# Rounded high-half copies for the LSTM state moved from GpSimd to VectorE, and the remaining GpSimd copies rewritten as multiplies by a constant one

A Trainium2 kernel in raw Bass, reviewed for correctness before it was run.

## The reference

~~~python
import numpy as np
import jax
import jax.numpy as jnp
def _softmax(x, axis=-1):
    return jax.nn.softmax(x, axis=axis)
def _gelu(x):
    return jax.nn.gelu(x, approximate=True)
def _silu(x):
    return jax.nn.silu(x)
def _sigmoid(x):
    return jax.nn.sigmoid(x)
def _layernorm(x, axis=-1, eps=1e-05):
    m = jnp.mean(x, axis=axis, keepdims=True)
    v = jnp.var(x, axis=axis, keepdims=True)
    return (x - m) / jnp.sqrt(v + eps)
def _scatter_add(tgt, idx, src, axis=0):
    return tgt.at[idx].add(src)
def _segment_sum(src, seg, n):
    return jax.ops.segment_sum(src, seg, n)
kernel_name = 'mk_adj_resnorm_d2_adj_r2_0dbd99'
def setup_inputs(seed: int=0):
    np.random.seed(seed)
    _w = jnp.asarray
    def _rec_inputs():
        import jax
        import jax.numpy as jnp
        _gk = jax.random.key(seed)
        x = -0.000125 + 0.9999 * jax.random.normal(jax.random.fold_in(_gk, 1), (128, 128, 128), jnp.float32)
        _w = (1.0 + jnp.arange(128, dtype=jnp.float32)) ** (-0.5)
        _w = _w / _w.mean()
        _pij = jnp.clip(0.0625 * _w[:, None] * _w[None, :], 0.0, 1.0)
        _a = jax.random.uniform(jax.random.fold_in(_gk, 2), (128, 128)) < _pij
        _a = jnp.logical_or(_a, jnp.swapaxes(_a, -1, -2))
        _a = jnp.logical_or(_a, jnp.eye(128, dtype=bool))
        _af = _a.astype(jnp.float32)
        _af = _af * jax.random.uniform(jax.random.fold_in(_gk, 3), (128, 128), jnp.float32, 0.05, 0.000488281)
        adj = _af
        return (x, adj)
    x, adj = _rec_inputs()
    def _L0_gnn_setup():
        import jax, jax.numpy as jnp
        import numpy as np
        B, T, D, H = (64, 1024, 128, 128)
        MAX_SKIP = 4
        def _lstm_last(Wih, Whh, bih, bhh, xs):
            N, _, Hd = xs.shape
            bias = bih + bhh
            def step(carry, x_t):
                h, c = carry
                g = x_t @ Wih.T + h @ Whh.T + bias
                i, f, gg, o = jnp.split(g, 4, axis=-1)
                c = jax.nn.sigmoid(f) * c + jax.nn.sigmoid(i) * jnp.tanh(gg)
                h = jax.nn.sigmoid(o) * jnp.tanh(c)
                return ((h, c), None)
            init = (jnp.zeros((N, Hd), xs.dtype), jnp.zeros((N, Hd), xs.dtype))
            (h_last, _), _ = jax.lax.scan(step, init, jnp.swapaxes(xs, 0, 1))
            return h_last
        key = jax.random.key(seed)
        ks = jax.random.split(key, 8)
        s = 0.05
        x = jax.random.normal(ks[0], (B, T, D), jnp.float32)
        adj = jax.random.uniform(ks[1], (T, T), jnp.float32) / T
        Wg0 = jax.random.normal(ks[2], (D, H), jnp.float32) * s
        bg0 = jnp.zeros((H,), jnp.float32)
        Wg1 = jax.random.normal(ks[3], (H, H), jnp.float32) * s
        bg1 = jnp.zeros((H,), jnp.float32)
        Wih = jax.random.normal(ks[4], (MAX_SKIP, 4 * H, H), jnp.float32) * s
        Whh = jax.random.normal(ks[5], (MAX_SKIP, 4 * H, H), jnp.float32) * s
        bih = jax.random.normal(ks[6], (MAX_SKIP, 4 * H), jnp.float32) * s
        bhh = jax.random.normal(ks[7], (MAX_SKIP, 4 * H), jnp.float32) * s
        return dict(x=x, adj=adj, Wg0=Wg0, bg0=bg0, Wg1=Wg1, bg1=bg1, Wih=Wih, Whh=Whh, bih=bih, bhh=bhh)
    _L0_gnn_all = _L0_gnn_setup()
    _L0_gnn_in = {k: v for k, v in _L0_gnn_all.items() if k in ('Wg0', 'bg0', 'Wg1', 'bg1', 'Wih', 'Whh', 'bih', 'bhh')}
    del _L0_gnn_all
    def _L1_gnn_setup():
        import jax, jax.numpy as jnp
        import numpy as np
        B, N, D, H = (4, 2048, 128, 128)
        key = jax.random.key(seed)
        ks = jax.random.split(key, 10)
        base_features = jax.random.normal(ks[0], (B, N, D), dtype=jnp.float32)
        pc = (jax.random.uniform(ks[1], (N, N)) < 8.0 / N).astype(jnp.float32)
        pc = pc * (1.0 - jnp.eye(N, dtype=jnp.float32))
        neighbor_mask = jnp.clip(pc + pc.T + jnp.eye(N, dtype=jnp.float32), 0.0, 1.0)
        s = 1.0 / np.sqrt(D)
        Wq = jax.random.normal(ks[2], (D, H), dtype=jnp.float32) * s
        Wk = jax.random.normal(ks[3], (D, H), dtype=jnp.float32) * s
        Wv = jax.random.normal(ks[4], (D, H), dtype=jnp.float32) * s
        Wo = jax.random.normal(ks[5], (H, D), dtype=jnp.float32) * (1.0 / np.sqrt(H))
        bq = jnp.zeros((H,), jnp.float32)
        bk = jnp.zeros((H,), jnp.float32)
        bv = jnp.zeros((H,), jnp.float32)
        bo = jnp.zeros((D,), jnp.float32)
        alpha = jnp.asarray(2.0, jnp.float32)
        gamma = jnp.asarray(0.3, jnp.float32)
        return dict(base_features=base_features, neighbor_mask=neighbor_mask, parent_child_mask=pc, Wq=Wq, bq=bq, Wk=Wk, bk=bk, Wv=Wv, bv=bv, Wo=Wo, bo=bo, alpha=alpha, gamma=gamma)
    _L1_gnn_all = _L1_gnn_setup()
    _L1_gnn_in = {k: v for k, v in _L1_gnn_all.items() if k in ('Wq', 'bq', 'Wk', 'bk', 'Wv', 'bv', 'Wo', 'bo', 'alpha', 'gamma')}
    del _L1_gnn_all
    return {'x': x, 'adj': adj, 'L0_gnn_Wg0': _L0_gnn_in['Wg0'], 'L0_gnn_bg0': _L0_gnn_in['bg0'], 'L0_gnn_Wg1': _L0_gnn_in['Wg1'], 'L0_gnn_bg1': _L0_gnn_in['bg1'], 'L0_gnn_Wih': _L0_gnn_in['Wih'], 'L0_gnn_Whh': _L0_gnn_in['Whh'], 'L0_gnn_bih': _L0_gnn_in['bih'], 'L0_gnn_bhh': _L0_gnn_in['bhh'], 'L1_gnn_Wq': _L1_gnn_in['Wq'], 'L1_gnn_bq': _L1_gnn_in['bq'], 'L1_gnn_Wk': _L1_gnn_in['Wk'], 'L1_gnn_bk': _L1_gnn_in['bk'], 'L1_gnn_Wv': _L1_gnn_in['Wv'], 'L1_gnn_bv': _L1_gnn_in['bv'], 'L1_gnn_Wo': _L1_gnn_in['Wo'], 'L1_gnn_bo': _L1_gnn_in['bo'], 'L1_gnn_alpha': _L1_gnn_in['alpha'], 'L1_gnn_gamma': _L1_gnn_in['gamma']}
def reference(x, adj, L0_gnn_Wg0, L0_gnn_bg0, L0_gnn_Wg1, L0_gnn_bg1, L0_gnn_Wih, L0_gnn_Whh, L0_gnn_bih, L0_gnn_bhh, L1_gnn_Wq, L1_gnn_bq, L1_gnn_Wk, L1_gnn_bk, L1_gnn_Wv, L1_gnn_bv, L1_gnn_Wo, L1_gnn_bo, L1_gnn_alpha, L1_gnn_gamma):
    import jax
    import jax.numpy as jnp
    def _L0_gnn_ref(x, adj, Wg0, bg0, Wg1, bg1, Wih, Whh, bih, bhh):
        import jax, jax.numpy as jnp
        import numpy as np
        B, T, D, H = (64, 1024, 128, 128)
        MAX_SKIP = 4
        def _lstm_last(Wih, Whh, bih, bhh, xs):
            N, _, Hd = xs.shape
            bias = bih + bhh
            def step(carry, x_t):
                h, c = carry
                g = x_t @ Wih.T + h @ Whh.T + bias
                i, f, gg, o = jnp.split(g, 4, axis=-1)
                c = jax.nn.sigmoid(f) * c + jax.nn.sigmoid(i) * jnp.tanh(gg)
                h = jax.nn.sigmoid(o) * jnp.tanh(c)
                return ((h, c), None)
            init = (jnp.zeros((N, Hd), xs.dtype), jnp.zeros((N, Hd), xs.dtype))
            (h_last, _), _ = jax.lax.scan(step, init, jnp.swapaxes(xs, 0, 1))
            return h_last
        h = jax.nn.relu(jnp.einsum('ts,bsh->bth', adj, x @ Wg0 + bg0))
        h = jax.nn.relu(jnp.einsum('ts,bsh->bth', adj, h @ Wg1 + bg1))
        Bv, Tv, Hd = h.shape
        for p in range(1, MAX_SKIP + 1):
            nw = Tv // p
            wins = h[:, :nw * p, :].reshape(Bv * nw, p, Hd)
            last = _lstm_last(Wih[p - 1], Whh[p - 1], bih[p - 1], bhh[p - 1], wins)
            idx = jnp.arange(nw) * p + (p - 1)
            h = h.at[:, idx, :].set(last.reshape(Bv, nw, Hd))
        return h
    def _L1_gnn_ref(base_features, neighbor_mask, parent_child_mask, Wq, bq, Wk, bk, Wv, bv, Wo, bo, alpha, gamma):
        import jax, jax.numpy as jnp
        import numpy as np
        B, N, D, H = (4, 2048, 128, 128)
        x = base_features
        Q = x @ Wq + bq
        K = x @ Wk + bk
        V = x @ Wv + bv
        scale = 1.0 / jnp.sqrt(jnp.asarray(K.shape[-1], x.dtype))
        scores = jnp.einsum('bnh,bmh->bnm', Q, K) * scale
        scores = scores + parent_child_mask[None] * alpha
        scores = jnp.where(neighbor_mask[None] == 0, jnp.asarray(-1000000000.0, x.dtype), scores)
        attn = jax.nn.softmax(scores, axis=-1)
        attn_out = jnp.einsum('bnm,bmh->bnh', attn, V)
        refined = attn_out @ Wo + bo + x
        child_sum = jnp.einsum('nm,bmd->bnd', parent_child_mask, refined)
        is_parent = (parent_child_mask.sum(axis=1) > 0).astype(x.dtype)
        delta = gamma * (child_sum - refined)
        return refined + delta * is_parent[None, :, None]
    x = _layernorm(x + _L0_gnn_ref(x, adj, L0_gnn_Wg0, L0_gnn_bg0, L0_gnn_Wg1, L0_gnn_bg1, L0_gnn_Wih, L0_gnn_Whh, L0_gnn_bih, L0_gnn_bhh), axis=-1)
    x = _layernorm(x + _L1_gnn_ref(x, adj, adj, L1_gnn_Wq, L1_gnn_bq, L1_gnn_Wk, L1_gnn_bk, L1_gnn_Wv, L1_gnn_bv, L1_gnn_Wo, L1_gnn_bo, L1_gnn_alpha, L1_gnn_gamma), axis=-1)
    return x
_drawn_inputs = setup_inputs
def setup_inputs(seed=0):
    import zlib
    import numpy as np
    out = dict(_drawn_inputs(seed))
    spreads = {'L0_gnn_bg0': (0.0, 0.8),
     'L0_gnn_bg1': (0.0, 0.8),
     'L1_gnn_bq': (0.0, 0.578),
     'L1_gnn_bk': (0.0, 0.8),
     'L1_gnn_bv': (0.0, 0.1),
     'L1_gnn_bo': (0.0, 0.1)}
    factors = {'L0_gnn_Wg0': 8.0,
     'L0_gnn_Wg1': 8.0,
     'L0_gnn_Wih': 6.582,
     'L0_gnn_Whh': 8.0,
     'L0_gnn_bhh': 2.686}
    for name, (base, spread) in spreads.items():
        noise = np.random.default_rng([zlib.crc32(name.encode()), seed]).standard_normal(out[name].shape)
        drawn = base * np.exp(spread * noise) if base else spread * noise
        out[name] = jnp.asarray(drawn.astype(out[name].dtype))
    for name, factor in factors.items():
        out[name] = (out[name] * factor).astype(out[name].dtype)
    return out
~~~

## The kernel before

This version passed the check below.

Parts that the change does not touch are left out, as marked.

~~~python
from contextlib import ExitStack
import concourse.bass as bass
from concourse import mybir
F32 = mybir.dt.float32
F32R = mybir.dt.float32r
ALU = mybir.AluOpType
ACT = mybir.ActivationFunctionType
AX = mybir.AxisListType
NB, T, D = 128, 128, 128
GB, QB = 16, 4
NG, NQ = NB // GB, GB // QB
QW = QB * T
GW = GB * T
MAX_SKIP = 4
EPS = 1e-5
MASKED = -1e30
SCALE = float(D) ** -0.5
GI, GF, GG, GO = range(4)
STEPS = ([(1, c, 0) for c in range(4)]
         + [(2, c, s) for s in range(2) for c in range(2)]
         + [(3, c, s) for s in range(3) for c in range(2)]
         + [(4, 0, s) for s in range(4)])
NCHUNK = {1: 4, 2: 2, 3: 2, 4: 1}
NSTEP = len(STEPS)
NSPLIT = NSTEP - 1
GRAPH = ("AGG1", "PROJ1", "AGG2", "PROJ2")
ATTN = ("LN1", "XT", "KQ", "VAL", "ROW", "SCORE", "MIX", "OUT")
FILL = [
# ... lines 29 to 47 left out
ORDER = [job for slot in FILL for job in slot]
FIRST = [sum(len(s) for s in FILL[:k]) for k in range(NSTEP + 1)]
ACT_PARTS = {"AGG1": [("hi", 0)], "PROJ1": [("hi", 1)], "AGG2": [("hi", 0)], "PROJ2": [("hi", 1)],
             "XT": [("hi", 0)], "KQ": [("hi", 0)], "VAL": [("hi", 0)],
             "SCORE": [("exp", 1), ("hi", 3)], "MIX": [("hi", 0)]}
DVE_PARTS = {"AGG1": [("lo", 1)], "PROJ1": [("sum", 0), ("lo", 2)], "AGG2": [("lo", 1)],
# ... lines 54 to 56 left out
POOL_PARTS = {"LN1": [("norm", 0)], "KQ": [("split", 0)], "SCORE": [("norm", 2)],
              "OUT": [("norm", 0)]}
SP_PARTS = {"KQ": [("load", 0)], "OUT": [("store", 0)]}
# ... lines 60 to 67 left out
def graph_resnorm_kernel(nc, x, adj, Wg0, bg0, Wg1, bg1, Wih, Whh, bih, bhh,
                         Wq, bq, Wk, bk, Wv, bv, Wo, bo, alpha, gamma, out):
    with ExitStack() as ctx:
        def sb(name, cols, dt=F32, rows=128):
            return ctx.enter_context(nc.sbuf_tensor(name, [rows, cols], dt))
        def sem(name):
            return ctx.enter_context(nc.semaphore(name))
        def quad(ap):
            return ap.rearrange("p (b t) -> p b t", b=QB)
        def spread(ap):
            return ap.unsqueeze(1).to_broadcast([128, QB, 128])
        gate_bank = [ctx.enter_context(nc.psum_tensor(f"gate_bank{i}", [128, 512], F32)) for i in range(4)]
        side_bank = [ctx.enter_context(nc.psum_tensor(f"side_bank{i}", [128, 512], F32)) for i in range(4)]
        ident = sb("ident", 128)
        adjT = [sb(f"adjT_{h}", 128, F32R) for h in ("hi", "lo")]
        wg0 = [sb(f"wg0_{h}", 128, F32R) for h in ("hi", "lo")]
        wg1 = [sb(f"wg1_{h}", 128, F32R) for h in ("hi", "lo")]
        kq = [sb(f"kq_{h}", 128, F32R) for h in ("hi", "lo")]
        vo = [sb(f"vo_{h}", 128, F32R) for h in ("hi", "lo")]
        row = [sb(f"row_{h}", 2, F32R) for h in ("hi", "lo")]
        mixT = [sb(f"mixT_{h}", 128, F32R) for h in ("hi", "lo")]
        resT = [sb(f"resT_{h}", 128, F32R) for h in ("hi", "lo")]
        wih = [sb(f"wih_{h}", 16 * 128, F32R) for h in ("hi", "lo")]
        whh = [sb(f"whh_{h}", 12 * 128, F32R) for h in ("hi", "lo")]
        gate_bias = sb("gate_bias", 16)
        bias1 = sb("bias1", 128)
        bias2 = sb("bias2", 128)
        key_bias = sb("key_bias", 1)
        mask_bias = sb("mask_bias", 128)
        out_bias = sb("out_bias", 128)
        half = sb("half", 8)
        inv_d = sb("inv_d", 4)
        eps = sb("eps", 4)
        neg_half = sb("neg_half", 4)
        xg = sb("xg", GW)
        xs = [[sb(f"xs{n}_{h}", QW, F32R) for h in ("hi", "lo")] for n in range(2)]
        agg1 = [sb(f"agg1_{h}", QW, F32R) for h in ("hi", "lo")]
        sum1 = sb("sum1", QW)
        h1 = [sb(f"h1_{h}", QW, F32R) for h in ("hi", "lo")]
        agg2 = [sb(f"agg2_{h}", QW, F32R) for h in ("hi", "lo")]
        sum2 = sb("sum2", QW)
        h2 = [sb(f"h2_{h}", GW, F32R) for h in ("hi", "lo")]
        state = [sb(f"state_{h}", GW, F32R) for h in ("hi", "lo")]
        final = sb("final", GW)
        gates = sb("gates", 2 * 4 * 512)
        cell = sb("cell", 2 * 512)
        cell_tanh = sb("cell_tanh", 512)
        fresh = sb("fresh", 512)
        hidden = [[sb(f"hidden{n}_{h}", 512, F32R) for h in ("hi", "lo")] for n in range(2)]
        x1 = sb("x1", GW)
        stats1 = sb("stats1", 4 * 6)
        stats2 = sb("stats2", 4 * 6)
        moments = sb("moments", 8 * 4)
        x1s = [[sb(f"x1s{n}_{h}", QW, F32R) for h in ("hi", "lo")] for n in range(3)]
        x1T = [[sb(f"x1T{n}_{h}", QW, F32R) for h in ("hi", "lo")] for n in range(2)]
        query = [sb(f"query_{h}", QW, F32R) for h in ("hi", "lo")]
        value = [[sb(f"value{n}_{h}", QW, F32R) for h in ("hi", "lo")] for n in range(2)]
        row_shift = sb("row_shift", 2 * QB)
        score = sb("score", QW)
        neg_max = sb("neg_max", QB)
        expo = sb("expo", QW)
        exp_sum = sb("exp_sum", QB)
        exp_inv = sb("exp_inv", QB)
        prob = sb("prob", QW)
        probs = [sb(f"probs_{h}", QW, F32R) for h in ("hi", "lo")]
        mix = [sb(f"mix_{h}", QW, F32R) for h in ("hi", "lo")]
        y2 = [sb(f"y2_{n}", QW) for n in range(2)]
        const_loaded = sem("const_loaded")
        lstm_loaded = sem("lstm_loaded")
# ... lines 137 to 180 left out
        def has_graph(it):
            return not isinstance(it, int) or it + 1 < NG
        def has_lstm(it):
            return not isinstance(it, int) or 0 <= it < NG
        def has_attn(it):
# ... lines 186 to 202 left out
        def gate_uses(it, gate, k):
            def uses(steps):
                return sum(1 for _, _, s in steps if gate != GF or s > 0)
            return it * uses(STEPS) + uses(STEPS[:k])
        def window(tile, p, chunk, s):
            nb = GB // NCHUNK[p]
            nw = T // p
            return tile[:, chunk * nb * T:(chunk + 1) * nb * T].rearrange(
                "h (b t) -> h b t", b=nb)[:, :, s:s + p * (nw - 1) + 1:p]
        def packed(tile, p):
            nb = GB // NCHUNK[p]
            nw = T // p
# ... lines 215 to 240 left out
        N_CONST = 15
        (PE_TRANSPOSED, PE_FOLDED, PE_SHIFTS, PE_MIXT, PE_OUTBIAS) = range(1, 6)
        PE_BIAS = 6
        PE_LSTM = 7
        LSTM_JOBS = [("ih", 1), ("ih", 2), ("ih", 3), ("ih", 4), ("hh", 2), ("hh", 3), ("hh", 4)]
        GATE_PARTS = [(0, 2, 0.5), (2, 3, 1.0), (3, 4, 0.5)]
        DVE_TRANSPOSED, DVE_WIDE = 1, 3
        SETUP = {}
# ... lines 249 to 253 left out
        DVE_AP = 8
        DVE_MIXT = 9
        DVE_SHIFT_ROWS = 10
        DVE_BIAS_ROWS = 11
        SETUP_DVE = 39 + 3 * len(LSTM_JOBS)
        SETUP_ACT = 1 + 3 * len(LSTM_JOBS)
# ... lines 260 to 270 left out
        def _(sp):
            def load_const(dst, src):
                sp.dma_start(dst, src).then_inc(const_loaded, 16)
            with nc.allow_non_contiguous_dma(reason="bias columns, 4 bytes each"):
                load_const(raw_at["adj"], adj)
                for name, w in (("Wq", Wq), ("Wk", Wk), ("Wv", Wv), ("Wo", Wo), ("Wg0", Wg0), ("Wg1", Wg1)):
                    load_const(raw_at[name], w)
                for name, b in (("bg0", bg0), ("bg1", bg1), ("bo", bo)):
                    load_const(raw_at[name], b.rearrange("(a d) -> a d", a=1).to_broadcast([128, 128]))
                for col, b in ((bq_col, bq), (bk_col, bk), (bv_col, bv)):
                    load_const(col, b.rearrange("(d a) -> d a", a=1))
                for col, b in ((alpha_col, alpha), (gamma_col, gamma)):
                    load_const(col, b.rearrange("(a d) -> a d", a=1).to_broadcast([128, 1]))
                for q in range(NQ):
                    sp.dma_start(quad(xg[:, q * QW:(q + 1) * QW]), x_quads[q]).then_inc(xg_loaded[q], 16)
                sp.dma_start(raw_ih[:].rearrange("r (g h) -> r g h", g=16),
                             Wih.rearrange("p (g r) h -> r (p g) h", g=4)).then_inc(lstm_loaded, 16)
# ... lines 288 to 291 left out
            def body(it):
                if has_graph(it) and (not isinstance(it, int) or it >= 0):
                    for q in range(NQ):
                        wait(sp, x_split, nth(it, q))
                        sp.dma_start(quad(xg[:, q * QW:(q + 1) * QW]),
                                     x_quads[(it + 1) * NQ + q]).then_inc(xg_loaded[q], 16)
                for stage, q in ORDER:
                    if stage == "KQ" and has_lstm(it):
                        if has_attn(it):
                            wait(sp, x1_split, nth(it - 1, q))
                        if isinstance(it, int) and it == 0:
                            sp.wait_ge(setup_dve, SETUP_DVE)
                        sp.dma_start(quad(x1[:, q * QW:(q + 1) * QW]),
                                     x_quads[it * NQ + q]).then_inc(x1_loaded[q], 16)
                    if stage == "OUT" and has_attn(it):
                        wait(sp, y2_ready, nth(it - 1, q))
                        sp.dma_start(out_quads[(it - 1) * NQ + q], quad(y2[q % 2][:])).then_inc(y2_stored[q % 2], 16)
            iterations(sp, body)
            for n in range(2):
                sp.wait_ge(y2_stored[n], 16 * NG * NQ // 2)
        @block.gpsimd
        def _(pool):
            pool.memset(half[:], 0.5).then_inc(setup_pool, 1)
            pool.memset(inv_d[:], 1.0 / D).then_inc(setup_pool, 1)
            pool.memset(eps[:], EPS).then_inc(setup_pool, 1)
            pool.memset(neg_half[:], -0.5).then_inc(setup_pool, 1)
            pool.memset(ident[:], 0.0).then_inc(setup_pool, 1)
            pool.wait_ge(setup_pool, 5)
            pool.affine_select(out=ident[:], in_=ident[:], compare_op=ALU.not_equal, fill=1.0,
                               base=0, pattern=[[-1, 128]], channel_multiplier=1).then_inc(setup_pool, 1)
            chained = [0]
            def body(it):
                ln_per_it = 2 * 10 * NQ
                if isinstance(it, int):
                    base = ln_per_it * max(it - 1, 0)
                else:
                    base = ln_per_it * (it - 1)
                chained[0] = 0
                def step(ins):
                    chained[0] += 1
                    ins.then_inc(pool_step, 1)
                    pool.wait_ge(pool_step, base + chained[0])
                def normalise(stats, tile, ready):
                    st = stats[:].rearrange("p (b s) -> p b s", s=6)
                    m = moments[:].rearrange("p (k b) -> p k b", b=QB)
                    pair = moments[:, 0:8].rearrange("p (k b) -> p b k", b=QB)
                    tt = pool.tensor_tensor
                    step(tt(pair, st[:, :, 1:5:3], half[:].rearrange("p (b k) -> p b k", b=QB), ALU.mult))
                    step(tt(m[:, 2], m[:, 0], m[:, 1], ALU.add))
                    step(tt(m[:, 3], m[:, 0], m[:, 1], ALU.subtract))
                    step(tt(m[:, 4], st[:, :, 2], st[:, :, 5], ALU.add))
                    step(tt(m[:, 5], m[:, 4], inv_d[:], ALU.mult))
                    step(tt(m[:, 6], m[:, 3], m[:, 3], ALU.mult))
                    step(tt(m[:, 7], m[:, 5], m[:, 6], ALU.add))
                    step(tt(m[:, 5], m[:, 7], eps[:], ALU.add))
                    step(tt(m[:, 6], m[:, 5], neg_half[:], ALU.pow))
                    step(tt(quad(tile), quad(tile), m[:, 2].unsqueeze(2).to_broadcast([128, QB, 128]), ALU.subtract))
                    tt(quad(tile), quad(tile), m[:, 6].unsqueeze(2).to_broadcast([128, QB, 128]),
                       ALU.mult).then_inc(ready, 1)
                def split_x(q):
                    g = it + 1
                    n = q % 2
                    src = xg[:, q * QW:(q + 1) * QW]
                    wait(pool, xg_loaded[q], 16 * (g + 1))
                    if not isinstance(it, int) or it >= 0 or q >= 2:
                        if q >= 2:
                            bank_read(pool, it, "AGG1", q - 2)
                        elif has_graph(it - 1):
                            bank_read(pool, it - 1, "AGG1", q + 2)
                    pool.tensor_copy(xs[n][0][:], src).then_inc(x_hi, 1)
                    wait(pool, x_hi, nth(g, q))
                    pool.tensor_tensor(xs[n][1][:], src, f32(xs[n][0][:]), ALU.subtract).then_inc(x_split, 1)
                if has_graph(it):
                    split_x(0)
                    split_x(1)
                for k in range(NSTEP):
                    if has_lstm(it) and k < NSPLIT:
                        p, c, s = STEPS[k]
                        wait(pool, h_full, it * NSTEP + (k + 1))
                        if s == p - 1:
                            pool.tensor_copy(window(state[0], p, c, s), window(final, p, c, s)).then_inc(h_hi, 1)
                        else:
                            pool.tensor_copy(packed(hidden[c][0], p), packed(fresh, p)).then_inc(h_hi, 1)
                    for position in range(FIRST[k], FIRST[k + 1] if k < NSTEP - 1 else len(ORDER) + 4):
                        for stage, q, part in due(POOL_PARTS, position):
                            if not present(it, stage):
                                continue
                            g = it - 1
                            if stage == "LN1":
                                wait(pool, y1_stats, nth(g, q))
                                normalise(stats1, x1[:, q * QW:(q + 1) * QW], x1_ready)
                            elif stage == "KQ":
                                src = x1[:, q * QW:(q + 1) * QW]
                                dst = x1s[q % 3]
                                wait(pool, x1_ready, nth(g, q))
                                pool.tensor_copy(dst[0][:], src).then_inc(x1_hi, 1)
                                wait(pool, x1_hi, nth(g, q))
                                pool.tensor_tensor(dst[1][:], src, f32(dst[0][:]), ALU.subtract).then_inc(x1_split, 1)
                            elif stage == "SCORE":
                                wait(pool, exp_inverse, nth(g, q))
                                pool.tensor_tensor(quad(prob[:]), quad(expo[:]),
                                                   exp_inv[:].unsqueeze(2).to_broadcast([128, QB, 128]),
                                                   ALU.mult).then_inc(prob_ready, 1)
                            else:
                                wait(pool, y2_stats, nth(g, q))
                                normalise(stats2, y2[q % 2][:], y2_ready)
                        if position < len(ORDER) and ORDER[position][0] == "AGG1" and has_graph(it):
                            q = ORDER[position][1]
                            if q + 2 < NQ:
                                split_x(q + 2)
            iterations(pool, body)
        @block.scalar
        def _(act):
            def copy(dst, src, **kw):
                return act.activation(dst, src, ACT.Copy, **kw)
            for j, (kind, p) in enumerate(LSTM_JOBS):
                act.wait_ge(setup_pe, PE_LSTM + j)
# ... lines 409 to 411 left out
            def side_part(it, stage, q, part):
                bank = side_bank[turn(it, stage, q)[0]][:]
                g = it + 1 if stage in GRAPH else it - 1
                done = act_hi[stage]
                if stage in ("AGG1", "AGG2", "XT", "VAL", "MIX"):
                    dst = {"AGG1": agg1, "AGG2": agg2, "XT": x1T[q % 2], "VAL": value[q % 2], "MIX": mix}[stage]
                    products_done(act, it, stage, q)
                    copy(dst[0][:], bank).then_inc(done, 1)
                elif stage == "KQ":
                    products_done(act, it, stage, q)
                    act.activation(query[0][:], bank, ACT.Identity, bias=key_bias[:, 0:1]).then_inc(done, 1)
                elif stage in ("PROJ1", "PROJ2"):
                    bank_read(act, it, stage, q)
                    src, dst = (sum1[:], h1[0][:]) if stage == "PROJ1" else (sum2[:], h2[0][:, q * QW:(q + 1) * QW])
                    act.activation(dst, src, ACT.Relu).then_inc(done, 1)
                elif part == "exp":
                    wait(act, score_max, nth(g, q))
# ... lines 429 to 435 left out
            def body(it):
                for k, (p, c, s) in enumerate(STEPS):
                    first = FIRST[k]
                    last = FIRST[k + 1] if k < NSTEP - 1 else len(ORDER) + 4
                    if has_lstm(it):
                        for gate in (GI, GG, GF, GO):
                            if gate == GF and s == 0:
                                continue
                            wait(act, gate_ready[gate], gate_uses(it, gate, k) + 1)
                            act.activation(packed(gate_tile(k, gate), p), packed(gate_bank[gate], p), ACT.Tanh,
                                           bias=gate_bias[:, w_index(p, gate):w_index(p, gate) + 1]
                                           ).then_inc(gate_read[gate], 1)
                    for position in range(first, last):
                        if position == first + 1 and has_lstm(it):
                            wait(act, cell_ready, it * NSTEP + (k + 1))
                            act.activation(packed(cell_tanh, p), packed(cell[:, c % 2 * 512:(c % 2 + 1) * 512], p),
                                           ACT.Tanh, scale=0.5).then_inc(cell_tanh_ready, 1)
                        for stage, q, part in due(ACT_PARTS, position):
                            if present(it, stage):
                                side_part(it, stage, q, part)
                    if last == first + 1 and has_lstm(it):
                        wait(act, cell_ready, it * NSTEP + (k + 1))
                        act.activation(packed(cell_tanh, p), packed(cell[:, c % 2 * 512:(c % 2 + 1) * 512], p),
                                       ACT.Tanh, scale=0.5).then_inc(cell_tanh_ready, 1)
            iterations(act, body)
        @block.vector
        def _(dve):
            count = [0]
            def done(ins):
                count[0] += 1
                ins.then_inc(setup_dve, 1)
            def own():
                dve.wait_ge(setup_dve, count[0])
            ts, tt, stt, cp = dve.tensor_scalar, dve.tensor_tensor, dve.scalar_tensor_tensor, dve.tensor_copy
            dve.wait_ge(const_loaded, 16 * N_CONST)
            dve.wait_ge(setup_pe, PE_TRANSPOSED)
            done(cp(transposed, side_bank[0][:]))
            done(cp(bq_wide, bq_col.to_broadcast([128, 128])))
            done(cp(bv_wide, bv_col.to_broadcast([128, 128])))
            assert count[0] == DVE_WIDE
            done(dve.reduce_sum(row_sum, raw_at["adj"], AX.X))
            own()
            done(ts(parent, row_sum, 0.0, gamma_col, ALU.is_gt, ALU.mult))
            own()
            done(ts(keep, parent, -1.0, 1.0, ALU.mult, ALU.add))
            own()
            dve.wait_ge(setup_pool, 6)
            done(ts(diagonal, ident[:], keep, None, ALU.mult))
            own()
            done(stt(out=mixing, in0=raw_at["adj"], scalar=parent, in1=diagonal, op0=ALU.mult, op1=ALU.add))
            assert count[0] == DVE_AP
            dve.wait_ge(setup_pe, PE_MIXT)
            done(cp(mixT_f, side_bank[3][:, 0:128]))
            assert count[0] == DVE_MIXT
            dve.wait_ge(setup_pe, PE_SHIFTS)
            done(tt(shift_rows, side_bank[2][:, 0:128], raw_at["bo"], ALU.add))
            assert count[0] == DVE_SHIFT_ROWS
            dve.wait_ge(lstm_loaded, 64)
            done(tt(bih_rows, bih_rows, bhh_rows, ALU.add))
            assert count[0] == DVE_BIAS_ROWS
            done(ts(key_bias[:], side_bank[2][:, 128:129], SCALE, None, ALU.mult))
            done(ts(row_f, side_bank[2][:, 129:130].to_broadcast([128, 2]), SCALE, None, ALU.mult))
            done(ts(row_const, side_bank[2][:, 130:131], SCALE, None, ALU.mult))
            dve.wait_ge(setup_pe, PE_FOLDED)
            done(cp(bias1[:], side_bank[1][:, 0:128]))
            done(cp(bias2[:], side_bank[1][:, 128:256]))
            done(ts(kq[0][:], side_bank[1][:, 256:384], SCALE, None, ALU.mult))
            done(cp(vo[0][:], side_bank[1][:, 384:512]))
            own()
            done(tt(resT_f, mixT_f, ident[:], ALU.add))
            done(cp(row[0][:], row_f))
            done(cp(adjT[0][:], adjT_f))
            done(cp(wg0[0][:], raw_at["Wg0"]))
            done(cp(wg1[0][:], raw_at["Wg1"]))
            done(cp(mixT[0][:], mixT_f))
            done(ts(mask_bias[:], raw_at["adj"], 0.0, MASKED, ALU.is_equal, ALU.mult))
            own()
            done(cp(resT[0][:], resT_f))
            done(stt(out=kq[1][:], in0=side_bank[1][:, 256:384], scalar=SCALE, in1=f32(kq[0][:]),
                     op0=ALU.mult, op1=ALU.subtract))
            done(tt(vo[1][:], side_bank[1][:, 384:512], f32(vo[0][:]), ALU.subtract))
            done(tt(row[1][:], row_f, f32(row[0][:]), ALU.subtract))
# ... lines 518 to 520 left out
            done(tt(mixT[1][:], mixT_f, f32(mixT[0][:]), ALU.subtract))
            done(stt(out=mask_bias[:], in0=raw_at["adj"], scalar=alpha_col, in1=mask_bias[:], op0=ALU.mult, op1=ALU.add))
            own()
            done(tt(resT[1][:], resT_f, f32(resT[0][:]), ALU.subtract))
# ... lines 525 to 542 left out
            def side_part(it, stage, q, part):
# ... lines 544 to 547 left out
                if stage in ("AGG1", "AGG2", "XT", "VAL", "MIX"):
                    dst = {"AGG1": agg1, "AGG2": agg2, "XT": x1T[q % 2], "VAL": value[q % 2], "MIX": mix}[stage]
                    wait(dve, act_hi[stage], nth(g, q))
                    tt(dst[1][:], bank, f32(dst[0][:]), ALU.subtract).then_inc(read, 1)
                elif stage == "KQ":
                    wait(dve, act_hi[stage], nth(g, q))
                    stt(out=query[1][:], in0=bank, scalar=key_bias[:, 0:1], in1=f32(query[0][:]),
                        op0=ALU.add, op1=ALU.subtract).then_inc(read, 1)
                elif stage in ("PROJ1", "PROJ2"):
# ... lines 557 to 560 left out
                    else:
# ... lines 562 to 564 left out
                        stt(out=lo, in0=total[:], scalar=0.0, in1=f32(hi), op0=ALU.max, op1=ALU.subtract
                            ).then_inc(h1_split if stage == "PROJ1" else h2_split, 1)
                elif stage == "LN1":
                    dst = x1[:, q * QW:(q + 1) * QW]
                    wait(dve, x1_loaded[q], 16 * (g + 1))
                    products_done(dve, it, stage, q)
                    stt(out=dst, in0=bank, scalar=0.5, in1=dst, op0=ALU.mult, op1=ALU.add).then_inc(read, 1)
                    bank_read(dve, it, stage, q)
                    wait(dve, x1_ready, nth(g, q) - 1)
# ... lines 574 to 576 left out
                elif stage == "ROW":
                    products_done(dve, it, stage, q)
                    cp(row_shift[:], bank[:, 0:2 * QB]).then_inc(read, 1)
                elif stage == "SCORE" and part == "sum":
                    products_done(dve, it, stage, q)
# ... lines 582 to 591 left out
                elif stage == "SCORE":
                    wait(dve, act_hi[stage], nth(g, q))
                    tt(probs[1][:], prob[:], f32(probs[0][:]), ALU.subtract).then_inc(prob_split, 1)
                else:
                    dst = y2[q % 2]
                    products_done(dve, it, stage, q)
                    wait(dve, y2_stored[q % 2], 16 * (g * 2 + q // 2))
                    tt(quad(dst[:]), quad(bank), spread(out_bias[:]), ALU.add).then_inc(read, 1)
                    bank_read(dve, it, stage, q)
                    wait(dve, y2_ready, nth(g, q) - 1)
                    for b in range(QB):
                        ins = dve.bn_stats(stats2[:, b * 6:b * 6 + 6], bat(dst, b))
                    ins.then_inc(y2_stats, 1)
            def new_cell(it, k):
                p, c, s = STEPS[k]
                ti, tf, tg = (packed(gate_tile(k, g), p) for g in (GI, GF, GG))
                old = packed(cell[:, c % 2 * 512:(c % 2 + 1) * 512], p)
                terms = sum(1 for _, _, s_ in STEPS if s_)
                before = 2 * (it * terms + sum(1 for _, _, s_ in STEPS[:k] if s_))
                wait(dve, gate_read[GG], gate_uses(it, GG, k) + 1)
                if s == 0:
                    stt(out=old, in0=ti, scalar=1.0, in1=tg, op0=ALU.add, op1=ALU.mult).then_inc(cell_ready, 1)
                    return
                stt(out=ti, in0=ti, scalar=1.0, in1=tg, op0=ALU.add, op1=ALU.mult).then_inc(cell_term, 1)
                wait(dve, gate_read[GF], gate_uses(it, GF, k) + 1)
                stt(out=tf, in0=tf, scalar=1.0, in1=old, op0=ALU.add, op1=ALU.mult).then_inc(cell_term, 1)
                wait(dve, cell_term, before + 2)
                stt(out=old, in0=tf, scalar=0.5, in1=ti, op0=ALU.mult, op1=ALU.add).then_inc(cell_ready, 1)
            def new_hidden(it, k):
                p, c, s = STEPS[k]
                to = packed(gate_tile(k, GO), p)
                kept = s == p - 1
                full = window(final, p, c, s) if kept else packed(fresh, p)
                wait(dve, gate_read[GO], gate_uses(it, GO, k) + 1)
                wait(dve, cell_tanh_ready, it * NSTEP + (k + 1))
                stt(out=full, in0=to, scalar=1.0, in1=packed(cell_tanh, p), op0=ALU.add, op1=ALU.mult
                    ).then_inc(h_full, 1)
                if k < NSPLIT:
                    hi, lo = ((window(t, p, c, s) for t in state) if kept else (packed(t, p) for t in hidden[c]))
                    wait(dve, h_hi, it * NSPLIT + (k + 1))
                    tt(lo, full, f32(hi), ALU.subtract).then_inc(h_split, 1)
            def body(it):
                for k in range(NSTEP):
                    first = FIRST[k]
                    last = FIRST[k + 1] if k < NSTEP - 1 else len(ORDER) + 4
                    if has_lstm(it):
                        new_cell(it, k)
                    for position in range(first, last):
                        if position == first + 1 and has_lstm(it):
                            new_hidden(it, k)
                        for stage, q, part in due(DVE_PARTS, position):
                            if present(it, stage):
                                side_part(it, stage, q, part)
                    if last == first + 1 and has_lstm(it):
                        new_hidden(it, k)
            iterations(dve, body)
        @block.tensor
        def _(pe):
            def mm(dst, lhsT, rhs, start, stop):
                return nc.tensor.matmul(dst, lhsT, rhs, start=start, stop=stop)
            pe.wait_ge(const_loaded, 16 * N_CONST)
            pe.wait_ge(setup_pool, 6)
            for i, name in enumerate(("adj", "Wq", "Wk", "Wv")):
                ins = nc.tensor.transpose(bat(side_bank[0], i), raw_at[name], ident[:])
            ins.then_inc(setup_pe, 1)
            pe.wait_ge(setup_dve, DVE_WIDE)
            mm(side_bank[1][:, 0:128], adjT_f, raw_at["bg0"], True, True)
            mm(side_bank[1][:, 128:256], raw_at["bg1"], adjT_f, True, True)
            mm(side_bank[1][:, 256:384], wqT, wkT, True, True)
            mm(side_bank[1][:, 384:512], wvT, raw_at["Wo"], True, True).then_inc(setup_pe, 1)
            mm(side_bank[2][:, 0:128], bv_wide, raw_at["Wo"], True, True)
            mm(side_bank[2][:, 128:129], wkT, bq_col, True, True)
            mm(side_bank[2][:, 129:130], wqT, bk_col, True, True)
            mm(side_bank[2][:, 130:131], bq_wide, bk_col, True, True).then_inc(setup_pe, 1)
            pe.wait_ge(setup_dve, DVE_AP)
            nc.tensor.transpose(side_bank[3][:, 0:128], mixing, ident[:]).then_inc(setup_pe, 1)
            pe.wait_ge(setup_dve, DVE_SHIFT_ROWS)
            mm(gate_bank[0][:, 0:128], mixT_f, shift_rows, True, True).then_inc(setup_pe, 1)
            pe.wait_ge(setup_dve, DVE_BIAS_ROWS)
            nc.tensor.transpose(gate_bank[1][:, 0:16], bih_rows, ident[0:16, 0:16]).then_inc(setup_pe, 1)
            pe.wait_ge(setup_dve, SETUP_DVE - 3 * len(LSTM_JOBS))
            for j, (kind, p) in enumerate(LSTM_JOBS):
                if j >= 4:
                    pe.wait_ge(setup_dve, SETUP_DVE - 3 * (len(LSTM_JOBS) - j + 3))
                src = raw_ih if kind == "ih" else raw_hh
                for gate in range(4):
                    ins = nc.tensor.transpose(bat(side_bank[j % 4], gate), bat(src, w_index(p, gate)), ident[:])
                ins.then_inc(setup_pe, 1)
            pe.wait_ge(setup_dve, SETUP_DVE)
            def three(dst, a, b, start, stop):
                mm(dst, a[0], b[0], start, False)
                mm(dst, a[0], b[1], False, False)
                return mm(dst, a[1], b[0], False, stop)
            def both(pair, cut):
                return [cut(t) for t in pair]
            def side_job(it, stage, q):
                number, before = turn(it, stage, q)
                bank = side_bank[number]
                g = it + 1 if stage in GRAPH else it - 1
                wait(pe, side_read[number], before)
                def per_batch(a, b_of):
                    for i in range(QB):
                        ins = three(bat(bank, i), both(a, lambda t: bat(t, i)), b_of(i), True, True)
                    return ins
                if stage == "AGG1":
                    wait(pe, x_split, nth(g, q))
                    ins = per_batch(xs[q % 2], lambda i: both(adjT, lambda t: t[:]))
                elif stage == "PROJ1":
                    bank_read(pe, it, "AGG1", q)
                    ins = per_batch(agg1, lambda i: both(wg0, lambda t: t[:]))
                elif stage == "AGG2":
                    wait(pe, h1_split, nth(g, q))
                    ins = per_batch(h1, lambda i: both(adjT, lambda t: t[:]))
                elif stage == "PROJ2":
                    bank_read(pe, it, "AGG2", q)
                    ins = three(bank[:], both(wg1, lambda t: t[:]), both(agg2, lambda t: t[:]), True, True)
                elif stage == "LN1":
                    wait(pe, h_full, NSTEP * (g + 1))
                    for i in range(QB):
                        ins = nc.tensor.transpose(bat(bank, i), bat(final, q * QB + i), ident[:])
                elif stage == "XT":
                    wait(pe, x1_ready, nth(g, q))
                    for i in range(QB):
                        ins = nc.tensor.transpose(bat(bank, i), bat(x1, q * QB + i), ident[:])
# ... lines 716 to 727 left out
                elif stage == "MIX":
                    wait(pe, prob_split, nth(g, q))
                    ins = per_batch(probs, lambda i: both(mixT, lambda t: t[:]))
                else:
                    wait(pe, x1_split, nth(g, q))
                    bank_read(pe, it, "MIX", q)
                    bank_read(pe, it, "VAL", q)
# ... lines 735 to 739 left out
            def lstm_step(it, k):
                p, c, s = STEPS[k]
                used = [g for g in (GI, GG, GF, GO) if g != GF or s > 0]
                if p == 1:
                    wait(pe, h2_split, nth(it, c))
                    inputs = both(h2, lambda t: window(t, 1, c, 0))
                else:
                    parents = [j for j in range(k) if STEPS[j][0] < p]
                    wait(pe, h_split, it * NSPLIT + (max(parents) + 1))
                    inputs = both(state, lambda t: window(t, p, c, s))
                for gate in used:
                    at = w_index(p, gate)
                    wait(pe, gate_read[gate], gate_uses(it, gate, k))
                    ins = three(packed(gate_bank[gate], p), both(wih, lambda t: bat(t, at)), inputs, True, s == 0)
                    if s == 0:
                        ins.then_inc(gate_ready[gate], 1)
                if s > 0:
                    wait(pe, h_split, it * NSPLIT + (STEPS.index((p, c, s - 1)) + 1))
                    for gate in used:
                        at = (p - 2) * 4 + gate
                        three(packed(gate_bank[gate], p), both(whh, lambda t: bat(t, at)),
                              both(hidden[c], lambda t: packed(t, p)), False, True).then_inc(gate_ready[gate], 1)
            def body(it):
                for k in range(NSTEP):
# ... lines 764 to 769 left out
_INS = ['x', 'adj', 'L0_gnn_Wg0', 'L0_gnn_bg0', 'L0_gnn_Wg1', 'L0_gnn_bg1', 'L0_gnn_Wih', 'L0_gnn_Whh',
        'L0_gnn_bih', 'L0_gnn_bhh', 'L1_gnn_Wq', 'L1_gnn_bq', 'L1_gnn_Wk', 'L1_gnn_bk', 'L1_gnn_Wv',
        'L1_gnn_bv', 'L1_gnn_Wo', 'L1_gnn_bo', 'L1_gnn_alpha', 'L1_gnn_gamma']
def kernel(**inputs):
# ... lines 774 to 779 left out
    for name in _INS:
        a = _np.ascontiguousarray(inputs[name]).reshape(_np.shape(inputs[name]) or (1,))
        arrays[f"in_{name}_dram"] = a
        args.append(nc.dram_tensor(f"in_{name}_dram", a.shape, _mybir.dt.from_np(a.dtype), kind="ExternalInput").ap())
    args.append(nc.dram_tensor("out_0_dram", (NB, T, D), F32, kind="ExternalOutput").ap())
# ... lines 785 to 788 left out
~~~

## The change

Each operand is split into a float32r high part and a low remainder so that three matmuls recover near-fp32 precision. The change takes the LSTM high-part copies off GpSimd and issues them on VectorE straight after the new hidden value, which removes a cross-engine round trip from the recurrent path. The other two GpSimd high-part copies, for `xs` and `x1s`, become `tensor_tensor` multiplies by a memset `one` column. The `setup_pool` thresholds rise by one to cover the extra memset.

~~~diff
--- before.py
+++ after.py
@@ -95,8 +95,9 @@
         key_bias = sb("key_bias", 1)
         mask_bias = sb("mask_bias", 128)
         out_bias = sb("out_bias", 128)
         half = sb("half", 8)
+        one = sb("one", 1)
         inv_d = sb("inv_d", 4)
         eps = sb("eps", 4)
         neg_half = sb("neg_half", 4)
         xg = sb("xg", GW)
@@ -311,13 +312,14 @@
                 sp.wait_ge(y2_stored[n], 16 * NG * NQ // 2)
         @block.gpsimd
         def _(pool):
             pool.memset(half[:], 0.5).then_inc(setup_pool, 1)
+            pool.memset(one[:], 1.0).then_inc(setup_pool, 1)
             pool.memset(inv_d[:], 1.0 / D).then_inc(setup_pool, 1)
             pool.memset(eps[:], EPS).then_inc(setup_pool, 1)
             pool.memset(neg_half[:], -0.5).then_inc(setup_pool, 1)
             pool.memset(ident[:], 0.0).then_inc(setup_pool, 1)
-            pool.wait_ge(setup_pool, 5)
+            pool.wait_ge(setup_pool, 6)
             pool.affine_select(out=ident[:], in_=ident[:], compare_op=ALU.not_equal, fill=1.0,
                                base=0, pattern=[[-1, 128]], channel_multiplier=1).then_inc(setup_pool, 1)
             chained = [0]
             def body(it):
@@ -357,22 +359,15 @@
                         if q >= 2:
                             bank_read(pool, it, "AGG1", q - 2)
                         elif has_graph(it - 1):
                             bank_read(pool, it - 1, "AGG1", q + 2)
-                    pool.tensor_copy(xs[n][0][:], src).then_inc(x_hi, 1)
+                    pool.tensor_tensor(xs[n][0][:], src, one[:].to_broadcast([128, QW]), ALU.mult).then_inc(x_hi, 1)
                     wait(pool, x_hi, nth(g, q))
                     pool.tensor_tensor(xs[n][1][:], src, f32(xs[n][0][:]), ALU.subtract).then_inc(x_split, 1)
                 if has_graph(it):
                     split_x(0)
                     split_x(1)
                 for k in range(NSTEP):
-                    if has_lstm(it) and k < NSPLIT:
-                        p, c, s = STEPS[k]
-                        wait(pool, h_full, it * NSTEP + (k + 1))
-                        if s == p - 1:
-                            pool.tensor_copy(window(state[0], p, c, s), window(final, p, c, s)).then_inc(h_hi, 1)
-                        else:
-                            pool.tensor_copy(packed(hidden[c][0], p), packed(fresh, p)).then_inc(h_hi, 1)
                     for position in range(FIRST[k], FIRST[k + 1] if k < NSTEP - 1 else len(ORDER) + 4):
                         for stage, q, part in due(POOL_PARTS, position):
                             if not present(it, stage):
                                 continue
@@ -383,9 +378,10 @@
                             elif stage == "KQ":
                                 src = x1[:, q * QW:(q + 1) * QW]
                                 dst = x1s[q % 3]
                                 wait(pool, x1_ready, nth(g, q))
-                                pool.tensor_copy(dst[0][:], src).then_inc(x1_hi, 1)
+                                pool.tensor_tensor(dst[0][:], src, one[:].to_broadcast([128, QW]),
+                                                   ALU.mult).then_inc(x1_hi, 1)
                                 wait(pool, x1_hi, nth(g, q))
                                 pool.tensor_tensor(dst[1][:], src, f32(dst[0][:]), ALU.subtract).then_inc(x1_split, 1)
                             elif stage == "SCORE":
                                 wait(pool, exp_inverse, nth(g, q))
@@ -478,9 +474,9 @@
             done(ts(parent, row_sum, 0.0, gamma_col, ALU.is_gt, ALU.mult))
             own()
             done(ts(keep, parent, -1.0, 1.0, ALU.mult, ALU.add))
             own()
-            dve.wait_ge(setup_pool, 6)
+            dve.wait_ge(setup_pool, 7)
             done(ts(diagonal, ident[:], keep, None, ALU.mult))
             own()
             done(stt(out=mixing, in0=raw_at["adj"], scalar=parent, in1=diagonal, op0=ALU.mult, op1=ALU.add))
             assert count[0] == DVE_AP
@@ -627,8 +623,10 @@
                 stt(out=full, in0=to, scalar=1.0, in1=packed(cell_tanh, p), op0=ALU.add, op1=ALU.mult
                     ).then_inc(h_full, 1)
                 if k < NSPLIT:
                     hi, lo = ((window(t, p, c, s) for t in state) if kept else (packed(t, p) for t in hidden[c]))
+                    wait(dve, h_full, it * NSTEP + (k + 1))
+                    cp(hi, full).then_inc(h_hi, 1)
                     wait(dve, h_hi, it * NSPLIT + (k + 1))
                     tt(lo, full, f32(hi), ALU.subtract).then_inc(h_split, 1)
             def body(it):
                 for k in range(NSTEP):
@@ -649,9 +647,9 @@
         def _(pe):
             def mm(dst, lhsT, rhs, start, stop):
                 return nc.tensor.matmul(dst, lhsT, rhs, start=start, stop=stop)
             pe.wait_ge(const_loaded, 16 * N_CONST)
-            pe.wait_ge(setup_pool, 6)
+            pe.wait_ge(setup_pool, 7)
             for i, name in enumerate(("adj", "Wq", "Wk", "Wv")):
                 ins = nc.tensor.transpose(bat(side_bank[0], i), raw_at[name], ident[:])
             ins.then_inc(setup_pe, 1)
             pe.wait_ge(setup_dve, DVE_WIDE)
~~~

## The check

The check is the build for the chip, then a run in the instruction-level simulator with its race detector on. The run must end, and the outputs must be finite and agree with the reference within bounds. The ways it can end:

A. it passes
B. a data race: two accesses to the same memory (SBUF, PSUM or DRAM) that nothing orders, a PSUM bank conflict among them
C. a semaphore race: a wait that different increments can meet, or an increment or clear that is not ordered with a wait and can change what the wait sees
D. deadlock or hang: instructions wait on each other for ever, whether the build finds the cycle, the simulator stops, or the run times out
E. NaN or inf turns up in an output or on the way
F. wrong values: finite, but they differ from the reference by more than the check allows
G. a read of memory that was never written or still holds another tile's data, or an access out of bounds
H. the build refuses the kernel: no space, an operand or instruction that the hardware rules do not allow, or a check of the builder such as low-precision accumulation
I. the chip stops the program with an error

## The review, before the run

**Setup count.** GpSimd now issues six memsets before `pool.wait_ge(setup_pool, 6)`, and `affine_select` makes seven. The visible readers of `ident`, on VectorE and TensorE, wait for 7. `one` is complete before `split_x(0)` reads it. No other `setup_pool` wait is visible. Safe.

**Space and shapes.** `one` adds 4 bytes per partition to roughly 205 kB of listed tiles, below about 208 KiB usable. `one[:].to_broadcast([128, QW])` is a stride-0 free dimension, as in `bq_col.to_broadcast([128, 128])`. A GpSimd `tensor_tensor` from F32 into F32R already existed for the low parts. Multiplying by 1.0 rounds as the copy did. Safe.

**New VectorE chain.** `stt(out=full...)` increments `h_full`, and VectorE waits `it * NSTEP + (k + 1)`. Then `cp(hi, full)` increments `h_hi`, VectorE waits `it * NSPLIT + (k + 1)`, and `tt(lo, ...)` increments `h_split`. Per trip that is 18 `h_full`, 17 `h_hi` and 17 `h_split`, as before. Both read-after-write steps carry a semaphore. TensorE still waits on `h_split`, which now covers `hi` too. No cycle appears, since every new self-wait names an earlier VectorE instruction.

**Overwriting `hidden[c][0]` and `state[0]`.** VectorE has waited on `gate_read[GO]`, GO is the last gate TensorE issues in the step, and TensorE completes in order. The step's TensorE reads are therefore finished. The `lo` tile already relied on this. Safe.

**What GpSimd lost.** The deleted block held `wait(pool, h_full, it * NSTEP + (k + 1))` at the top of nearly every step. That wait also tied GpSimd to TensorE's progress: `h_full(k)` follows TensorE's LSTM matmuls for step k, and these follow the side jobs of earlier steps. Each buffer GpSimd touches or releases needs rechecking.

- `xs`: `bank_read(pool, it, "AGG1", q - 2)` remains. Safe.
- `xg`: GpSimd is the only reader and `x_split` releases it. Safe.
- `stats1`, `stats2`, `y2`: VectorE waits on `x1_ready` or `y2_ready`, and SP waits on `y2_ready`. Safe.
- `expo`, `exp_inv`, `prob`: chained by `exp_inverse`, `prob_ready`, `act_hi` and `prob_split`, as far as the visible lines show.
- `x1s[q % 3]`: KQ(3) reuses slot 0, which is safe if OUT(0) precedes it in `ORDER`. GpSimd then waits on `y2_stats` at OUT(0).
- `x1`: this place deserves the least trust.

**`x1` in detail.** After normalisation, `x1` quarter q has two readers: GpSimd at KQ, and TensorE at XT, `nc.tensor.transpose(bat(bank, i), bat(x1, q * QB + i), ident[:])`. SP refills that quarter after only `wait(sp, x1_split, nth(it - 1, q))`. `x1_split` comes from GpSimd's KQ subtract, whose waits are `x1_ready` and `x1_hi`, both incremented by GpSimd itself. No visible wait there names XT's transpose or its evacuation.

Previously, if XT(q) sat in an earlier step than KQ(q), this chain ordered them: XT, a later step's LSTM matmuls, `gate_ready`, `gate_read`, `h_full`, GpSimd KQ, `x1_split`, the DMA. The link through `h_full` is now gone. GpSimd can normalise quarter q, split it and release it while TensorE has not issued XT(q). The refill would then be unordered with the transpose read, and in time could replace normalised data with the next group's raw `x`.

Another GpSimd wait between XT(q) and KQ(q) could still order them by accident: `y1_stats` of a later LN1, `exp_inverse`, `y2_stats`, or the AGG1 `bank_read`. All four quarters need such cover. LN1 jobs must fall in the first steps because step c overwrites `final` chunk c, so they can help only early quarters. Only AGG1(0) and AGG1(1) trigger `split_x(q + 2)`. The hidden `FILL` table decides the rest, and full cover looks unlikely. The first attention trip is it = 1, where SP already refills `x1` for the next group.

**PSUM.** GpSimd never touches it, and the gate-bank and side-bank handshakes are unchanged.

Chances: A 0.30, B 0.59, C 0.02, D 0.02, E 0.01, F 0.03, G 0.01, H 0.02, I 0.00.

Forecast: B.

## The result

The version failed with a data race.

~~~text
RaceCondition: Single-core race (core 0)
WRITE(x1) without proper synchronization with prior op READ(x1) which is PE instruction #729, but this WRITE is only synchronized with PE instructions through #728. The current op is SDMA packets on HWDGE queue of SP (qSPDynamicHW) engines 0,1,2,3,4,5,6,7,8,9,10,11,12,13,14,15 (#35 on engine 0).
Prior Instruction I-5319 :  PE Matmult wait:S[x1_ready]>=1 out=[dt.float32@side_bank2_set:[[512, 128], [1, 128]]] in=[dt.float32@ident_set:[[128, 128], [1, 128]], dt.float32@x1_set:[[2048, 128], [1, 128]]] start_tensor_calc=True stop_tensor_calc=True is_transpose=True tile_size=(128, 128) tile_position=(0, 0) 
Current Instruction I-100 :  SP DMACopy wait:S[x1_split]>=1 out=[dt.float32@x1_set:[[2048, 128], [128, 4], [1, 128]]] in=[dt.float32@in_x_dram_set+262144:[[128, 128], [16384, 4], [1, 128]]] queue=qSPDynamicHW mode=Copy oob_is_err=True cce_op=AluOpType.bypass single_packet=False ant_dge_precooked=True  update:S[x1_loaded0]+=16
~~~

## The repair

A later version passed the same check. Against the failing version:

~~~diff
--- before.py
+++ after.py
@@ -294,18 +294,19 @@
                 if has_graph(it) and (not isinstance(it, int) or it >= 0):
                     for q in range(NQ):
                         wait(sp, x_split, nth(it, q))
                         sp.dma_start(quad(xg[:, q * QW:(q + 1) * QW]),
                                      x_quads[(it + 1) * NQ + q]).then_inc(xg_loaded[q], 16)
                 for stage, q in ORDER:
                     if stage == "KQ" and has_lstm(it):
                         if has_attn(it):
                             wait(sp, x1_split, nth(it - 1, q))
+                            products_done(sp, it, "XT", q)
                         if isinstance(it, int) and it == 0:
                             sp.wait_ge(setup_dve, SETUP_DVE)
                         sp.dma_start(quad(x1[:, q * QW:(q + 1) * QW]),
                                      x_quads[it * NQ + q]).then_inc(x1_loaded[q], 16)
                     if stage == "OUT" and has_attn(it):
                         wait(sp, y2_ready, nth(it - 1, q))
                         sp.dma_start(out_quads[(it - 1) * NQ + q], quad(y2[q % 2][:])).then_inc(y2_stored[q % 2], 16)
             iterations(sp, body)
             for n in range(2):
~~~

## Why

**Two readers, one release.** After normalisation, each quarter of `x1` has two visible readers. GpSimd reads it at KQ through `src = x1[:, q * QW:(q + 1) * QW]`. TensorE reads it at XT through `nc.tensor.transpose(bat(bank, i), bat(x1, q * QB + i), ident[:])`. Both start from `x1_ready`.

SP refills the quarter after `wait(sp, x1_split, nth(it - 1, q))`. `x1_split` is incremented by the GpSimd subtract at KQ. It therefore reports that GpSimd has finished with the quarter and says nothing directly about TensorE.

**What held before.** The deleted GpSimd block opened nearly every LSTM step with `wait(pool, h_full, it * NSTEP + (k + 1))`. `h_full` for step k follows `gate_read[GO]`, which follows `gate_ready` from TensorE's matmuls of that step. VectorE's own program order may also have carried its XT work into `h_full`. So `x1_split` carried TensorE's progress at second hand, and the earlier version passed. With the copies moved to VectorE, the wait went too.

**Reading the message.** The DMA source offset is 262144. One batch is 128 × 128 = 16384 elements, so this is batch 16, which is `x_quads[4]` with `it` = 1 and `q` = 0. The update `x1_loaded0` agrees, and `x1_split>=1` is the release for quarter 0 of group 0.

The prior read waits on `x1_ready>=1`, and its `x1` pattern has no offset. It is the first of the four transposes of XT for that quarter, TensorE instruction #729.

The DMA is ordered after TensorE only through #728, one instruction short. TensorE issues the other three transposes later, so they are not covered either. Some other wait on the path reaches #728; which one is not shown.

**The repair.** The only added line is `products_done(sp, it, "XT", q)`, after the `x1_split` wait and before the DMA. ScalarE calls the same helper for the same stage and quarter before it reads the bank that XT filled. SP now waits for XT of this trip and quarter to finish as well as for the GpSimd split.

This is a cure. The refill waits for completion of the very read that was unordered, and `x1_split` still covers the other reader. VectorE's earlier LN1 accesses to the quarter come before `x1_ready`, hence before both waits. The added wait can be met, since XT reads the previous load and not the one SP is about to issue. The repaired version passed.

**What has no part in it.** The repair leaves the multiplies by `one`, the `setup_pool` thresholds of 6 and 7, and the VectorE chain `h_full`, `cp(hi, full)`, `h_hi`, `tt(lo, ...)` as they were. None of them caused this report.

**What is not settled.** The `FILL` table and the bodies of `wait` and `products_done` are among the lines left out. Which of the two routes through `h_full` supplied the old order is therefore not proved. Keeping the bare `h_full` wait on GpSimd might also have passed, but it would have restored order only by schedule; not run. Whether quarters 1 to 3 were also exposed is not shown, because only one report is printed.

## On a chip

It could do harm on a chip: the Trainium skill, "Trainium Architecture — The Big Picture", says engines run in parallel, are ordered only by semaphores, and that unsynchronised access to the same memory is a real hazard. If TensorE lagged, the DMA could put the next group's raw `x` under the XT transposes, and the output would be silently wrong. How often the timing would allow this is not shown.

## The review in hindsight

The review forecast B and named the buffer, the weak wait and the unordered read. The deciding step was to ask what else the deleted line ordered: "That wait also tied GpSimd to TensorE's progress". It then went through the buffers GpSimd shares with other engines, and found that for `x1` "No visible wait there names XT's transpose or its evacuation." It also placed the first possible failure at it = 1, where the message puts it.

One point was left open. The review allowed that LN1 waits might by accident cover the first quarters: "so they can help only early quarters". The report came on quarter 0, where the remaining order stopped one TensorE instruction short, so such cover was not enough even there. This contradicts nothing the review said.

## What to carry to other kernels

When work moves off an engine, its waits can leave with it, so list every later semaphore that engine raises and ask what those waits had been ordering for others. For each buffer that a DMA refills, name all readers and check that the refill waits on each one's completion, not only on the reader that happens to finish last under the present schedule. An order that runs through an unrelated semaphore is easily lost; a direct wait on the read, as in the repair, does not depend on such a route.
